# Keeping a quarter of the convolution chunks resident in SBUF across the edge, conv and node stages, and moving the conv scaling to GpSimd

A Trainium2 kernel in raw Bass, reviewed for correctness before it was run.

## The reference

~~~python
import numpy as np
import jax
import jax.numpy as jnp
def _softmax(x, axis=-1):
    return jax.nn.softmax(x, axis=axis)
def _gelu(x):
    return jax.nn.gelu(x, approximate=True)
def _silu(x):
    return jax.nn.silu(x)
def _sigmoid(x):
    return jax.nn.sigmoid(x)
def _layernorm(x, axis=-1, eps=1e-05):
    m = jnp.mean(x, axis=axis, keepdims=True)
    v = jnp.var(x, axis=axis, keepdims=True)
    return (x - m) / jnp.sqrt(v + eps)
def _scatter_add(tgt, idx, src, axis=0):
    return tgt.at[idx].add(src)
def _segment_sum(src, seg, n):
    return jax.ops.segment_sum(src, seg, n)
kernel_name = 'mk_gnn_resnorm_d2_gnn_r32_0ab05b'
def setup_inputs(seed: int=0):
    np.random.seed(seed)
    _w = jnp.asarray
    def _rec_inputs():
        import jax
        import jax.numpy as jnp
        _gk = jax.random.key(seed)
        x = -0.000202 + 1 * jax.random.normal(jax.random.fold_in(_gk, 1), (50000, 128), jnp.float32)
        src = jax.random.randint(jax.random.fold_in(_gk, 2), (50000,), 0, 50000, jnp.int32)
        dst = jnp.minimum((50000 * jax.random.uniform(jax.random.fold_in(_gk, 3), (50000,)) ** 2.0).astype(jnp.int32), 49999)
        _o = jnp.argsort(dst, stable=True)
        src = src[_o]
        dst = dst[_o]
        return (x, src, dst)
    x, src, dst = _rec_inputs()
    def _L0_gnn_setup():
        import jax, jax.numpy as jnp
        import numpy as np
        N_NODES = 50000
        N_EDGES = 18750
        D_IN = 128
        D_OUT = 128
        BN_EPS = 1e-05
        key = jax.random.key(seed)
        ks = jax.random.split(key, 6)
        X = jax.random.normal(ks[0], (N_NODES, D_IN), dtype=jnp.float32)
        W = jax.random.normal(ks[1], (D_IN, D_OUT), dtype=jnp.float32) * (1.0 / np.sqrt(D_IN))
        Wres = jax.random.normal(ks[2], (D_IN, D_OUT), dtype=jnp.float32) * (1.0 / np.sqrt(D_IN))
        gamma = jnp.ones((D_OUT,), dtype=jnp.float32)
        beta = jnp.zeros((D_OUT,), dtype=jnp.float32)
        src = jax.random.randint(ks[3], (N_EDGES,), 0, N_NODES, dtype=jnp.int32)
        dst = jax.random.randint(ks[4], (N_EDGES,), 0, N_NODES, dtype=jnp.int32)
        return {'X': X, 'W': W, 'Wres': Wres, 'gamma': gamma, 'beta': beta, 'src': src, 'dst': dst}
    _L0_gnn_all = _L0_gnn_setup()
    _L0_gnn_in = {k: v for k, v in _L0_gnn_all.items() if k in ('W', 'Wres', 'gamma', 'beta')}
    del _L0_gnn_all
    def _L1_gnn_setup():
        import jax, jax.numpy as jnp
        import numpy as np
        N = 50000
        E = 25000
        D = 128
        L = 2
        EPS = 1e-05
        def _layer_norm(y, g, b):
            mu = jnp.mean(y, axis=-1, keepdims=True)
            var = jnp.mean((y - mu) ** 2, axis=-1, keepdims=True)
            return (y - mu) * jax.lax.rsqrt(var + EPS) * g + b
        key = jax.random.key(seed)
        ks = jax.random.split(key, 16)
        x = jax.random.normal(ks[0], (N, D), dtype=jnp.float32)
        edge_index = jax.random.randint(ks[1], (2, E), 0, N, dtype=jnp.int64)
        s = 1.0 / np.sqrt(D)
        s2 = 1.0 / np.sqrt(2 * D)
        return {'x': x, 'edge_index': edge_index, 'W_enc': jax.random.normal(ks[2], (D, D), jnp.float32) * s, 'b_enc': jnp.zeros((D,), jnp.float32), 'msg_W1': jax.random.normal(ks[3], (L, D, 2 * D), jnp.float32) * s2, 'msg_b1': jnp.zeros((L, D), jnp.float32), 'msg_W2': jax.random.normal(ks[4], (L, D, D), jnp.float32) * s, 'msg_b2': jnp.zeros((L, D), jnp.float32), 'upd_W': jax.random.normal(ks[5], (L, D, 2 * D), jnp.float32) * s2, 'upd_b': jnp.zeros((L, D), jnp.float32), 'ln_g': jnp.ones((L, D), jnp.float32), 'ln_b': jnp.zeros((L, D), jnp.float32), 'W_out': jax.random.normal(ks[6], (D, D), jnp.float32) * s, 'b_out': jnp.zeros((D,), jnp.float32)}
    _L1_gnn_all = _L1_gnn_setup()
    _L1_gnn_in = {k: v for k, v in _L1_gnn_all.items() if k in ('W_enc', 'b_enc', 'msg_W1', 'msg_b1', 'msg_W2', 'msg_b2', 'upd_W', 'upd_b', 'ln_g', 'ln_b', 'W_out', 'b_out')}
    del _L1_gnn_all
    return {'x': x, 'src': src, 'dst': dst, 'L0_gnn_W': _L0_gnn_in['W'], 'L0_gnn_Wres': _L0_gnn_in['Wres'], 'L0_gnn_gamma': _L0_gnn_in['gamma'], 'L0_gnn_beta': _L0_gnn_in['beta'], 'L1_gnn_W_enc': _L1_gnn_in['W_enc'], 'L1_gnn_b_enc': _L1_gnn_in['b_enc'], 'L1_gnn_msg_W1': _L1_gnn_in['msg_W1'], 'L1_gnn_msg_b1': _L1_gnn_in['msg_b1'], 'L1_gnn_msg_W2': _L1_gnn_in['msg_W2'], 'L1_gnn_msg_b2': _L1_gnn_in['msg_b2'], 'L1_gnn_upd_W': _L1_gnn_in['upd_W'], 'L1_gnn_upd_b': _L1_gnn_in['upd_b'], 'L1_gnn_ln_g': _L1_gnn_in['ln_g'], 'L1_gnn_ln_b': _L1_gnn_in['ln_b'], 'L1_gnn_W_out': _L1_gnn_in['W_out'], 'L1_gnn_b_out': _L1_gnn_in['b_out']}
def reference(x, src, dst, L0_gnn_W, L0_gnn_Wres, L0_gnn_gamma, L0_gnn_beta, L1_gnn_W_enc, L1_gnn_b_enc, L1_gnn_msg_W1, L1_gnn_msg_b1, L1_gnn_msg_W2, L1_gnn_msg_b2, L1_gnn_upd_W, L1_gnn_upd_b, L1_gnn_ln_g, L1_gnn_ln_b, L1_gnn_W_out, L1_gnn_b_out):
    import jax
    import jax.numpy as jnp
    def _L0_gnn_ref(X, W, Wres, gamma, beta, src, dst):
        import jax, jax.numpy as jnp
        import numpy as np
        N_NODES = 50000
        N_EDGES = 18750
        D_IN = 128
        D_OUT = 128
        BN_EPS = 1e-05
        N = X.shape[0]
        ones_e = jnp.ones(src.shape[0], dtype=X.dtype)
        deg_out = jnp.clip(jax.ops.segment_sum(ones_e, src, num_segments=N), 1.0)
        deg_in = jnp.clip(jax.ops.segment_sum(ones_e, dst, num_segments=N), 1.0)
        norm_src = jax.lax.rsqrt(deg_out)[:, None]
        norm_dst = jax.lax.rsqrt(deg_in)[:, None]
        h = X * norm_src
        agg = jax.ops.segment_sum(h[src], dst, num_segments=N)
        agg = agg * norm_dst
        gX = jax.nn.relu(agg @ W)
        gX = gX + jax.nn.relu(X @ Wres)
        mean = jnp.mean(gX, axis=0)
        var = jnp.mean(jnp.square(gX - mean), axis=0)
        out = gamma * (gX - mean) * jax.lax.rsqrt(var + BN_EPS) + beta
        return out
    def _L1_gnn_ref(x, edge_index, W_enc, b_enc, msg_W1, msg_b1, msg_W2, msg_b2, upd_W, upd_b, ln_g, ln_b, W_out, b_out):
        import jax, jax.numpy as jnp
        import numpy as np
        N = 50000
        E = 25000
        D = 128
        L = 2
        EPS = 1e-05
        def _layer_norm(y, g, b):
            mu = jnp.mean(y, axis=-1, keepdims=True)
            var = jnp.mean((y - mu) ** 2, axis=-1, keepdims=True)
            return (y - mu) * jax.lax.rsqrt(var + EPS) * g + b
        h = x @ W_enc.T + b_enc
        row, col = (edge_index[0], edge_index[1])
        n_layers = msg_W1.shape[0]
        for l in range(n_layers):
            m = jnp.concatenate([h[row], h[col]], axis=-1)
            m = jax.nn.relu(m @ msg_W1[l].T + msg_b1[l])
            m = m @ msg_W2[l].T + msg_b2[l]
            agg = jax.ops.segment_sum(m, col, num_segments=h.shape[0])
            upd = jnp.concatenate([h, agg], axis=-1) @ upd_W[l].T + upd_b[l]
            h = _layer_norm(h + upd, ln_g[l], ln_b[l])
        return h @ W_out.T + b_out
    edge_index = jnp.stack([src, dst])
    x = _layernorm(x + _L0_gnn_ref(x, L0_gnn_W, L0_gnn_Wres, L0_gnn_gamma, L0_gnn_beta, src, dst), axis=-1)
    x = _layernorm(x + _L1_gnn_ref(x, edge_index, L1_gnn_W_enc, L1_gnn_b_enc, L1_gnn_msg_W1, L1_gnn_msg_b1, L1_gnn_msg_W2, L1_gnn_msg_b2, L1_gnn_upd_W, L1_gnn_upd_b, L1_gnn_ln_g, L1_gnn_ln_b, L1_gnn_W_out, L1_gnn_b_out), axis=-1)
    return x
_drawn_inputs = setup_inputs
def setup_inputs(seed=0):
    import zlib
    import numpy as np
    out = dict(_drawn_inputs(seed))
    spreads = {'L0_gnn_gamma': (1.0, 0.2),
     'L0_gnn_beta': (0.0, 0.1),
     'L1_gnn_b_enc': (0.0, 0.1),
     'L1_gnn_msg_b1': (0.0, 0.1),
     'L1_gnn_msg_b2': (0.0, 0.1),
     'L1_gnn_upd_b': (0.0, 0.1),
     'L1_gnn_ln_g': (1.0, 0.2),
     'L1_gnn_ln_b': (0.0, 0.1),
     'L1_gnn_b_out': (0.0, 0.1)}
    factors = {}
    for name, (base, spread) in spreads.items():
        noise = np.random.default_rng([zlib.crc32(name.encode()), seed]).standard_normal(out[name].shape)
        drawn = base * np.exp(spread * noise) if base else spread * noise
        out[name] = jnp.asarray(drawn.astype(out[name].dtype))
    for name, factor in factors.items():
        out[name] = (out[name] * factor).astype(out[name].dtype)
    return out
~~~

## The kernel before

This version passed the check below.

Parts that the change does not touch are left out, as marked.

~~~python
from contextlib import ExitStack
import concourse.bass as bass
from concourse import mybir
F32, F16, I32 = mybir.dt.float32, mybir.dt.float16, mybir.dt.int32
ALU, ACT, AX = mybir.AluOpType, mybir.ActivationFunctionType, mybir.AxisListType
P = 128
N, E, D, L = 50000, 50000, 128, 2
J = 4
CH = P * J
NC = -(-N // CH)
NPAD = NC * CH
LAST = (N - (NC - 1) * CH) // J
COLS = NC * J
TP = 392
EFULL = E // TP
EREST = E - EFULL * TP
ESPLIT = EFULL // 16 * 16
SG = 8
SNG = TP // SG
HI, HP, LO = 25, 32, 16
QT = TP // 4
NCHUNK = TP // J
S = 2 * TP
NB = S // 4
RE = 64
RC = 8
RG = 4
HR, QR, BEHIND = 3, 3, 2
XR = 4
DB, DR = 4, 3
SHARE = 4
PRE = 48
W = P + J
EW = -(-NCHUNK // 3)
EPS = 1e-5
class Mem:
    def semaphore(self, nc, name):
        self.sems.append(nc.alloc_semaphore(self.tag + name))
        return self.sems[-1]
def chunk(table, c):
    return table[bass.ds(c * CH, CH), :].rearrange("(p j) d -> p (j d)", j=J)
def chunk_rows(table, c):
    if is_last(c):
        return table[c * CH:N, :].rearrange("(p j) d -> p (j d)", j=J)
    return chunk(table, c)
def each_chunk(eng, ring, body):
    turns = (NC - 1) // ring
    for b in range(ring):
# ... lines 49 to 58 left out
def parts(c):
    return LAST if is_last(c) else P
def slot_uses(ring, b):
    return len(range(b, NC, ring))
def finish_degrees(nc, m, dve, k, ps_hist, s_root):
    nc.vector.tensor_scalar(m.norm[:, k, :], ps_hist[:, 0:COLS], 1.0, None, ALU.max).then_inc(s_root, 1)
    dve.wait_ge(s_root, 2)
    nc.vector.reciprocal(m.norm[:, k, :], m.norm[:, k, :])
def rank_stage(nc, m, a):
    with ExitStack() as ctx:
        sem = lambda n: m.semaphore(nc, n)
        sb = lambda n, s, d=F32: ctx.enter_context(nc.sbuf_tensor(m.tag + n, s, d))
        pb = lambda n, k: ctx.enter_context(nc.psum_tensor(m.tag + n, [P, k, 512], F32))
# ... lines 72 to 96 left out
        with nc.Block() as block:
# ... lines 98 to 108 left out
            @block.gpsimd
            def _(pool):
                nc.gpsimd.iota(iota_f[:], pattern=[[1, COLS]], base=0, channel_multiplier=0,
                               allow_small_or_imprecise_dtypes=True).then_inc(s_iota, 1)
# ... lines 113 to 329 left out
def place_stage(nc, m, x):
    R = 4
    with ExitStack() as ctx:
        sem = lambda n: m.semaphore(nc, n)
        sb = lambda n, s, d=F32: ctx.enter_context(nc.sbuf_tensor(m.tag + n, s, d))
        pb = lambda n: ctx.enter_context(nc.psum_tensor(m.tag + n, [P, 512], F32))
# ... lines 336 to 439 left out
def plan_stage(nc, m):
    K = TP // 4
    with ExitStack() as ctx:
        sem = lambda n: m.semaphore(nc, n)
        sb = lambda n, s, d=F32: ctx.enter_context(nc.sbuf_tensor(m.tag + n, s, d))
        pb = lambda n, k: ctx.enter_context(nc.psum_tensor(m.tag + n, [P, k, 512], F32))
# ... lines 446 to 471 left out
        with nc.Block() as block:
# ... lines 473 to 613 left out
            def _(pe):
# ... lines 615 to 654 left out
                R = S // 7
# ... lines 656 to 660 left out
            def _(act):
                R = S // 7
# ... lines 663 to 668 left out
def edge_stage(nc, m, table, table_q, agg, degrees, x=None):
    F = P + 1 if degrees else P
    AW = W if degrees else P
    AR = 3 if degrees else QR
    where = (lambda j: (j // 2) * 512 + (j % 2) * W) if degrees else (lambda j: j * P)
    with ExitStack() as ctx:
        sem = lambda n: m.semaphore(nc, n)
        sb = lambda n, s, d=F32: ctx.enter_context(nc.sbuf_tensor(m.tag + n, s, d))
        pb = lambda n, k, b=2: ctx.enter_context(nc.psum_tensor(m.tag + n, [P, b, k], F32))
# ... lines 678 to 700 left out
        with nc.Block() as block:
            @block.sync
            def _(sp):
                if not degrees:
                    for c in range(RC):
                        sp.dma_start(q_ring[:, c * CH:(c + 1) * CH], chunk(table_q, turn_back(c))).then_inc(s_q[0] if c else s_q_first, 16)
                    sp.wait_ge(s_q_first, 16)
                    sp.sem_inc(s_n, 1)
# ... lines 709 to 715 left out
                for c in range(NCHUNK):
# ... lines 717 to 720 left out
                    if degrees:
                        sp.dma_start(agg[to * P:(to + 1) * P, :], acc[:, at * J * W:(at + 1) * J * W]).then_inc(s_out[c % 2], 16)
                        sp.dma_start(m.deg[:, 1, to * J:(to + 1) * J], acc[:, at * J * W:(at + 1) * J * W].rearrange("p (j w) -> p j w", w=W)[:, :, D],
                                     allow_slow_non_contiguous=True).then_inc(s_out[c % 2], 16)
                    else:
                        sp.dma_start(agg[to * P:(to + 1) * P, :], acc[:, at * CH:(at + 1) * CH]).then_inc(s_out[c % 2], 16)
                        if c + RC < NCHUNK:
                            sp.dma_start(q_ring[:, at * CH:(at + 1) * CH], chunk(table_q, turn_back(c + RC))).then_inc(s_q[c % 2], 16)
                    if c >= 1:
                        landed(c - 1)
                landed(NCHUNK - 1)
            @block.gpsimd
            def _(pool):
                if degrees:
                    pool.sem_inc(s_prow, first)
                def landed(g):
                    pool.wait_ge(s_row[g % RG], 64 * (g // RG + 1 - first // RG))
                    pool.sem_inc(s_prow, 1)
                for g in range(first, NCHUNK):
                    if g >= RE // 4:
                        k = g - RE // 4
                        if k % 24 == 0:
                            ends = load(mybir.EngineType.Pool, m.tile_end[0:1, k // 3:k // 3 + 8])
                        pool.wait_ge(s_seg if degrees else s_pq, third(ends, k))
                        pool.sem_inc(s_go, 1)
                    for j in range(4):
                        e = 4 * g + j
                        nc.gpsimd.indirect_dma_start(
                            out=ring[:, e % RE * W:e % RE * W + P], out_offset=None, in_=table[:, :],
                            in_offset=bass.IndirectOffsetOnAxis(ap=m.esrc[:, e:e + 1], axis=0)).then_inc(s_row[g % RG], 16)
                    if g >= first + RG - 2:
                        landed(g - (RG - 2))
# ... lines 753 to 755 left out
            def _(dve):
# ... lines 757 to 759 left out
                def hot(i):
                    if i >= HR:
                        dve.wait_ge(s_seg, i - HR + 1)
                    nc.vector.tensor_tensor(onehot[:, i % HR, :, :], m.iota[:, 0:P].unsqueeze(1).to_broadcast([P, 4, P]),
                                            m.drel[:, 4 * i:4 * i + 4].unsqueeze(2).to_broadcast([P, 4, P]), ALU.is_equal).then_inc(s_hot_v, 1)
                def chain(i):
                    if i % 8 == 0:
                        slots[0] = load(mybir.EngineType.DVE, m.slots[0:1, i:i + 8])
                    place = [acc[:, bass.ds(slots[0][i % 8] // (1 << (7 + 5 * j)) % 32 * AW, F)] for j in range(4)]
                    for at in place:
                        nc.vector.lower_ap(at)
                    dve.wait_ge(s_seg, i + 1)
                    for j in range(4):
                        s = 4 * i + j
                        to = place[j]
                        if s >= 1:
                            dve.wait_ge(s_chain, s)
                        nc.vector.scalar_tensor_tensor(out=to, in0=to, scalar=m.keep[:, s:s + 1], in1=ps_a[:, i % AR, where(j):where(j) + F],
                                                       op0=ALU.mult, op1=ALU.add).then_inc(s_chain, 1)
                def relu_x(c):
                    dve.wait_ge(s_res, c + 1)
                    if c >= XR:
                        dve.wait_ge(s_kept[c % XR], 16 * (c // XR))
                    nc.vector.tensor_scalar(r_out[:, c % XR, :], ps_r[:, 0, :], 0.0, None, ALU.max).then_inc(s_r, 1)
                lag = 2 if degrees else BEHIND + 1
                for i in range(NB + (lag + 2 if degrees else lag)):
                    if i < NB and (not degrees or i % SHARE == SHARE - 1):
                        hot(i)
                    if lag <= i < NB + lag:
                        chain(i - lag)
                    if degrees and i >= 5 and i % 2 == 1:
                        relu_x((i - 5) // 2)
                if degrees:
                    dve.wait_ge(s_n, RC + NCHUNK)
                    nc.vector.tensor_scalar(m.norm[:, 1, :], m.deg[:, 1, :], 1.0, None, ALU.max).then_inc(s_root, 1)
                    dve.wait_ge(s_root, 2)
                    nc.vector.reciprocal(m.norm[:, 1, :], m.norm[:, 1, :])
            @block.scalar
            def _(act):
                if degrees:
                    def load_x(c):
                        if c >= XR:
                            act.wait_ge(s_flip_x, c - XR + 1)
                        act.dma_start(xin[0:parts(c), c % XR, :], chunk_rows(x, c)).then_inc(s_x[c % XR], 16)
                    def copy_x(c):
                        act.wait_ge(s_flip_x, c + 1)
# ... lines 806 to 808 left out
                    def keep(c):
                        act.wait_ge(s_r, c + 1)
                        act.dma_start(m.table_r[c * P:(c + 1) * P, :], r_out[:, c % XR, :]).then_inc(s_kept[c % XR], 16)
                    def hot_a(i):
                        if i >= HR:
# ... lines 814 to 816 left out
                        act.wait_ge(s_gap, 4 * (i - i // SHARE) + 4)
                        nc.scalar.activation(onehot[:, i % HR, :, :], onehot[:, i % HR, :, :], ACT.Relu, bias=m.one[:], scale=-1.0).then_inc(s_hot, 1)
                    for c in range(XR):
                        load_x(c)
                    for i in range(2 * NC + 7):
                        if i < NB and i % SHARE != SHARE - 1:
                            hot_a(i)
                        if i % 2 == 1:
                            if 0 <= (i - 3) // 2 < NC:
                                copy_x((i - 3) // 2)
                            if XR <= (i + 3) // 2 < NC:
                                load_x((i + 3) // 2)
                        elif i >= 8:
                            keep((i - 8) // 2)
                    for b in range(XR):
                        act.wait_ge(s_kept[b], 16 * slot_uses(XR, b))
                    act.wait_ge(s_root, 1)
                    nc.scalar.activation(m.norm[:, 1, :], m.norm[:, 1, :], ACT.Sqrt).then_inc(s_root, 1)
                else:
                    def load_drel(g):
                        if g >= DR:
                            act.wait_ge(s_turned, 2 * DB * (g - DR + 1))
                        act.dma_start(d_ring[:, g % DR, :], m.table_d[0:1, g * DB * CH:(g + 1) * DB * CH].to_broadcast([P, DB * CH])).then_inc(s_d[g % DR], 16)
                    def turn(i):
                        g = i // DB
                        if i % DB == 0:
                            if g + DR - 1 < NB // DB:
                                load_drel(g + DR - 1)
# ... lines 845 to 847 left out
                        to = turned[:, i % QR, :]
                        nc.scalar.activation(to, d_ring[:, g % DR, i % DB * CH:(i % DB + 1) * CH], ACT.Abs, bias=m.minus_lane[:]).then_inc(s_turned, 1)
                        act.wait_ge(s_turned, 2 * i + 1)
                        nc.scalar.activation(to, to, ACT.Relu, bias=m.one[:], scale=-1.0).then_inc(s_turned, 1)
                    for g in range(DR - 1):
                        load_drel(g)
# ... lines 854 to 863 left out
            def _(pe):
# ... lines 865 to 911 left out
                def flip_x(c):
                    pe.wait_ge(s_x[c % XR], 16 * (c // XR + 1))
                    if c >= 1:
                        pe.wait_ge(s_x_t, c)
# ... lines 916 to 918 left out
                def product_x(c):
                    pe.wait_ge(s_x_t, c + 1)
                    if c >= 1:
                        pe.wait_ge(s_r, c)
                    nc.tensor.matmul(ps_r[:, 0, :], m.wres[:], x_t[:, c % 2, :], start=True, stop=True).then_inc(s_res, 1)
                def batch(i):
                    if degrees:
# ... lines 926 to 928 left out
                            flip_x(i // 2)
                        if i % 2 == 1 and i >= 3:
                            product_x((i - 3) // 2)
                        return
                    if i < NB:
                        fetch(i)
                    if i >= BEHIND:
                        segment(i - BEHIND)
                    if i < NB:
                        combine(i)
                for i in range(NB + 2):
                    batch(i)
RING = 4
def pipelined(eng, steps):
    lags = [lag for _, lag in steps]
    first = -(-(RING + max(lags)) // RING)
    end = (NC - 1 + min(lags)) // RING
    def straight(steps_from, steps_to):
        for s in range(steps_from, steps_to):
            for body, lag in steps:
                c = s - lag
                if 0 <= c < NC:
                    body(c, c % RING, c // RING)
    straight(0, RING * first)
    with eng.Fori(first, end) as i:
        for b in range(RING):
            for body, lag in steps:
                body(i * RING + (b - lag), (b - lag) % RING, i + (b - lag) // RING)
    straight(RING * end, NC + max(lags))
def reused(c, ring):
    return not (isinstance(c, int) and c < ring)
def conv_stage(nc, m):
    with ExitStack() as ctx:
        sem = lambda n: m.semaphore(nc, n)
        sb = lambda n, ring=2: ctx.enter_context(nc.sbuf_tensor(m.tag + n, [P, ring, CH], F32))
        pb = lambda n: ctx.enter_context(nc.psum_tensor(m.tag + n, [P, 2, CH], F32))
        r_in, g_t = (sb(n, RING) for n in ("r_in", "g_t"))
        sum_a = ctx.enter_context(nc.sbuf_tensor(m.tag + "sum_a", [P, RING, J * W], F32))
        agg, agg_t = (sb(n) for n in ("agg", "agg_t"))
        ps_a, ps_g = (pb(n) for n in ("ps_a", "ps_g"))
        s_sa, s_r, s_store = ([sem(f"{n}{b}") for b in range(RING)] for n in ("s_sa", "s_r", "s_store"))
        s_agg, s_flip_a, s_agg_t, s_conv, s_g, s_stat = (sem(n) for n in ("s_agg", "s_flip_a", "s_agg_t", "s_conv", "s_g", "s_stat"))
        rows = lambda t: t.rearrange("p (j d) -> p j d", j=J)
        with nc.Block() as block:
            @block.sync
            def _(sp):
                def load(c, b, turn):
                    if reused(c, RING):
                        sp.wait_ge(s_agg, c - (RING - 1))
                    sp.dma_start(sum_a[:, b, :], m.table_s[bass.ds(c * P, P), :]).then_inc(s_sa[b], 16)
                def load_r(c, b, turn):
                    if reused(c, RING):
                        sp.wait_ge(s_g, c - (RING - 1))
                    sp.dma_start(r_in[:, b, :], m.table_r[bass.ds(c * P, P), :]).then_inc(s_r[b], 16)
                def store(c, b, turn):
                    sp.wait_ge(s_g, c + 1)
                    sp.dma_start(m.table_g[bass.ds(c * P, P), :], g_t[:, b, :]).then_inc(s_store[b], 16)
                pipelined(sp, [(load, 0), (load_r, 1), (store, 5)])
                for b in range(RING):
                    sp.wait_ge(s_store[b], 16 * slot_uses(RING, b))
            @block.vector
            def _(dve):
                wide = lambda b: sum_a[:, b, :].rearrange("p (j w) -> p j w", w=W)
                def scale(c, b, turn):
                    dve.wait_ge(s_sa[b], turn * 16 + 16)
                    if reused(c, 2):
                        dve.wait_ge(s_flip_a, c - 1)
                    nc.vector.tensor_tensor(rows(agg[:, b % 2, :]), wide(b)[:, :, 0:D],
                                            m.norm[:, 1, bass.ds(c * J, J)].unsqueeze(2).to_broadcast([P, J, D]), ALU.mult).then_inc(s_agg, 1)
                def add(c, b, turn):
                    dve.wait_ge(s_conv, c + 1)
                    dve.wait_ge(s_r[b], turn * 16 + 16)
                    if reused(c, RING):
                        dve.wait_ge(s_store[b], turn * 16)
                        dve.wait_ge(s_stat, c - (RING - 1))
                    nc.vector.scalar_tensor_tensor(out=g_t[:, b, :], in0=ps_g[:, b % 2, :], scalar=0.0, in1=r_in[:, b, :],
                                                   op0=ALU.max, op1=ALU.add).then_inc(s_g, 1)
                def stats(c, b, turn):
                    dve.wait_ge(s_g, c + 1)
                    if is_last(c):
                        for j in range(J):
                            last = nc.vector.bn_stats(m.stats[:, c + j, :], g_t[:, b, j * P:j * P + LAST])
                    else:
                        last = nc.vector.bn_stats(m.stats[:, bass.ds(c, 1), :].rearrange("p o s -> p (o s)"), g_t[:, b, :])
                    last.then_inc(s_stat, 1)
                pipelined(dve, [(scale, 0), (add, 2), (stats, 3)])
            @block.scalar
            def _(act):
                def copy_agg(c, b, turn):
                    act.wait_ge(s_flip_a, c + 1)
                    if reused(c, 2):
                        act.wait_ge(s_conv, c - 1)
                    nc.scalar.copy(agg_t[:, b % 2, :], ps_a[:, b % 2, :]).then_inc(s_agg_t, 1)
                pipelined(act, [(copy_agg, 0)])
            @block.tensor
            def _(pe):
                def flip(c, b, turn):
                    pe.wait_ge(s_agg, c + 1)
                    if reused(c, 2):
                        pe.wait_ge(s_agg_t, c - 1)
                    for j in range(J):
                        last = nc.tensor.transpose(ps_a[:, b % 2, j * P:(j + 1) * P], agg[:, b % 2, j * P:(j + 1) * P], m.ident[:])
                    last.then_inc(s_flip_a, 1)
                def product(c, b, turn):
                    pe.wait_ge(s_agg_t, c + 1)
                    if reused(c, 2):
                        pe.wait_ge(s_g, c - 1)
                    nc.tensor.matmul(ps_g[:, b % 2, :], m.w0[:], agg_t[:, b % 2, :], start=True, stop=True).then_inc(s_conv, 1)
                pipelined(pe, [(flip, 0), (product, 1)])
def node_stage(nc, m, x, out, layer):
    conv, final = layer < 0, layer == L - 1
    nxt = layer + 1
    with ExitStack() as ctx:
        sem = lambda n: m.semaphore(nc, n)
        sems = lambda n: [sem(f"{n}{b}") for b in range(RING)]
        sb = lambda n, ring=RING: ctx.enter_context(nc.sbuf_tensor(m.tag + n, [P, ring, CH], F32))
        small = lambda n, k: ctx.enter_context(nc.sbuf_tensor(m.tag + n, [P, 2, J, k], F32))
        one = lambda n, k: ctx.enter_context(nc.sbuf_tensor(m.tag + n, [P, k], F32))
        pbank = lambda n, k: ctx.enter_context(nc.psum_tensor(m.tag + n, [P, k, CH], F32))
# ... lines 1048 to 1064 left out
             "s_z_t", "s_proj", "s_out_p", "s_out_q", "s_extra_m", "s_extra", "s_added", "s_flip_x", "s_v", "s_stat2", "s_aggr2",
             "s_std2", "s_rstd2", "s_res", "s_go"))
        rows = lambda t: t.rearrange("p (j d) -> p j d", j=J)
        over_j = lambda t: t.unsqueeze(1).to_broadcast([P, J, D])
        with nc.Block() as block:
            @block.sync
            def _(sp):
                if conv:
                    sp.wait_ge(s_pad, 1)
                def load(c, b, turn):
                    if reused(c, RING):
                        sp.wait_ge(s_sum, c - (RING - 1))
                    sp.dma_start(in_a[:, b, :], (m.table_g if conv else m.table_t)[bass.ds(c * P, P), :]).then_inc(s_a[b], 16)
                    if conv:
                        if reused(c, RING):
                            sp.wait_ge(s_y, c - (RING - 1))
                        sp.dma_start(in_x[0:parts(c), b, :], chunk_rows(x, c)).then_inc(s_x[b], 16)
                    else:
                        sp.dma_start(in_z[:, b, :], m.table_z[layer][bass.ds(c * P, P), :]).then_inc(s_z[b], 16)
                def load_x1(c, b, turn):
                    if reused(c, RING):
                        sp.wait_ge(s_proj, c - (RING - 1))
                    sp.dma_start(in_x[:, b, :], m.table_z[0][bass.ds(c * P, P), :]).then_inc(s_x[b], 16)
                def store(c, b, turn):
                    if final:
                        sp.wait_ge(s_res, c * J + J)
                        sp.dma_start(chunk_rows(out, c), res[0:parts(c), b, :]).then_inc(s_store["r"][b], 16)
                        return
                    sp.wait_ge(s_z_t, c + 1)
                    sp.dma_start(m.table_z[nxt][bass.ds(c * P, P), :], z_t[:, b, :]).then_inc(s_store["z"][b], 16)
                    sp.wait_ge(s_out_p, c + 1)
                    sp.dma_start(chunk(m.table_p[nxt], c), p_out[:, b, :]).then_inc(s_store["p"][b], 16)
                pipelined(sp, [(load, 0)] + ([(load_x1, 4), (store, 11)] if final else [(store, 7)]))
                for b in range(RING):
                    for k in ("r",) if final else ("z", "p"):
                        sp.wait_ge(s_store[k][b], 16 * slot_uses(RING, b))
            @block.gpsimd
            def _(pool):
                def add_bias(c, b, turn):
                    pool.wait_ge(s_x[b], turn * 16 + 16)
                    nc.gpsimd.tensor_tensor(rows(in_x[:, b, :]), rows(in_x[:, b, :]), over_j(bias[:]), ALU.add).then_inc(s_added, 1)
                def make_extra(c, b, turn):
                    if reused(c, RING):
                        pool.wait_ge(s_y, c - (RING - 1))
                    nc.gpsimd.tensor_tensor(rows(extra[:, b, :]), over_j(m.ub2[:, layer, :]),
                                            m.deg[:, 1, bass.ds(c * J, J)].unsqueeze(2).to_broadcast([P, J, D]), ALU.mult).then_inc(s_extra_m, 1)
                    pool.wait_ge(s_extra_m, c + 1)
                    nc.gpsimd.tensor_tensor(rows(extra[:, b, :]), rows(extra[:, b, :]), over_j(m.bu[:, layer, :]), ALU.add).then_inc(s_extra, 1)
                if conv:
                    pool.wait_ge(s_bias, 2)
                    pipelined(pool, [(add_bias, 0)])
                else:
                    pipelined(pool, [(make_extra, 0)])
            @block.scalar
            def _(act):
# ... lines 1120 to 1122 left out
                def root(mv, rstd, s_aggr, s_std, s_done):
                    def body(c, b, turn):
                        act.wait_ge(s_aggr, c * J + J)
                        if reused(c, 2):
# ... lines 1127 to 1129 left out
                def norm_y(c, b, turn):
                    act.wait_ge(s_shift if conv else s_rstd, c + 1)
                    if reused(c, RING):
                        act.wait_ge(s_flip_z, c - (RING - 1))
                    for j in range(J):
                        src, dst = y[:, b, j * D:(j + 1) * D], z[:, b, j * D:(j + 1) * D]
                        if conv:
                            nc.scalar.activation(dst, src, ACT.Identity, scale=rstd[:, b % 2, j, :], bias=shift[:, b % 2, j, :]).then_inc(s_norm, 1)
                        else:
                            nc.scalar.activation(dst, src, ACT.Copy, scale=rstd[:, b % 2, j, :]).then_inc(s_norm, 1)
                def norm_v(c, b, turn):
                    act.wait_ge(s_rstd2, c + 1)
                    if reused(c, RING):
                        act.wait_ge(s_store["r"][b], turn * 16)
                    for j in range(J):
                        nc.scalar.activation(res[:, b, j * D:(j + 1) * D], v[:, b, j * D:(j + 1) * D], ACT.Copy,
                                             scale=rstd2[:, b % 2, j, :]).then_inc(s_res, 1)
                def copy_z(c, b, turn):
                    act.wait_ge(s_flip_z, c + 1)
                    if reused(c, RING):
                        act.wait_ge(s_proj, c - (RING - 1))
                        if not final:
                            act.wait_ge(s_store["z"][b], turn * 16)
                    nc.scalar.copy(z_t[:, b, :], ps_t[:, b % 2, :]).then_inc(s_z_t, 1)
                def evacuate_q(c, b, turn):
                    act.wait_ge(s_proj, c + 1)
                    if reused(c, RING):
                        act.wait_ge(s_store["q"][b], turn * 16)
                    nc.scalar.copy(q_out[:, b, :], ps_q[:, b % 2, :]).then_inc(s_out_q, 1)
                def store_q(c, b, turn):
                    act.wait_ge(s_out_q, c + 1)
                    act.dma_start(chunk(m.table_q[nxt], c), q_out[:, b, :]).then_inc(s_store["q"][b], 16)
                root_y = root(mv, rstd, s_aggr, s_std, s_norm)
                if final:
                    root_v = root(mv2, rstd2, s_aggr2, s_std2, s_res)
                    pipelined(act, [(norm_y, 4), (norm_v, 9), (root_y, 2), (root_v, 7), (copy_z, 5)])
                else:
                    pipelined(act, [(root_y, 2), (copy_z, 4), (norm_y, 3), (evacuate_q, 5), (store_q, 6)])
                    for b in range(RING):
                        act.wait_ge(s_store["q"][b], 16 * slot_uses(RING, b))
            @block.tensor
            def _(pe):
                part = lambda t, b, j: t[:, b, j * P:(j + 1) * P]
                if conv:
                    pe.wait_ge(s_coef, 7)
                    nc.tensor.matmul(ps_q[:, 0, 0:D], spread[:], m.ident[:], start=True, stop=True).then_inc(s_bias, 1)
                    pe.wait_ge(s_bias, 2)
                def flip(c, b, turn):
                    pe.wait_ge(s_a[b], turn * 16 + 16)
                    if reused(c, 2):
                        pe.wait_ge(s_y, c - 1)
                    for j in range(J):
                        last = nc.tensor.matmul(part(ps_y, b % 2, j), part(in_a, b, j), diag[:], start=True, stop=True)
                    last.then_inc(s_sum, 1)
                def update(c, b, turn):
                    pe.wait_ge(s_a[b], turn * 16 + 16)
                    pe.wait_ge(s_z[b], turn * 16 + 16)
                    if reused(c, 2):
                        pe.wait_ge(s_y, c - 1)
                    for j in range(J):
                        to = part(ps_y, b % 2, j)
                        nc.tensor.matmul(to, part(in_a, b, j), m.uw[:, layer, :], start=True, stop=False)
                        last = nc.tensor.matmul(to, part(in_z, b, j), m.wproj[:, layer, 2 * D:3 * D], start=False, stop=True)
                    last.then_inc(s_sum, 1)
                def flip_z(c, b, turn):
                    pe.wait_ge(s_norm, c * J + J)
                    if reused(c, 2):
# ... lines 1197 to 1199 left out
                    last.then_inc(s_flip_z, 1)
                def project(c, b, turn):
                    pe.wait_ge(s_z_t, c + 1)
                    if final:
                        pe.wait_ge(s_x[b], turn * 16 + 16)
                    if reused(c, 2):
                        pe.wait_ge(s_v if final else s_out_q, c - 1)
                        if not final:
                            pe.wait_ge(s_out_p, c - 1)
                    for j in range(J):
                        if final:
                            nc.tensor.matmul(part(ps_q, b % 2, j), part(in_x, b, j), m.ident[:], start=True, stop=False)
                            last = nc.tensor.matmul(part(ps_q, b % 2, j), part(z_t, b, j), m.wout[:], start=False, stop=True)
                        else:
                            nc.tensor.matmul(part(ps_q, b % 2, j), part(z_t, b, j), m.wproj[:, nxt, D:2 * D], start=True, stop=True)
                            last = nc.tensor.matmul(part(ps_p, b % 2, j), part(z_t, b, j), m.wproj[:, nxt, 0:D], start=True, stop=True)
                    last.then_inc(s_proj, 1)
                if conv:
                    pipelined(pe, [(flip, 1), (flip_z, 4), (project, 5)])
                elif final:
                    pipelined(pe, [(flip_z, 5), (update, 1), (project, 6)])
                else:
                    pipelined(pe, [(flip_z, 4), (update, 1), (project, 5)])
            @block.vector
            def _(dve):
                if conv:
                    links = [0]
                    def link(ins):
                        links[0] += 1
                        ins.then_inc(s_coef, 1)
                        dve.wait_ge(s_coef, links[0])
# ... lines 1231 to 1242 left out
                def make_y(c, b, turn):
                    dve.wait_ge(s_sum, c + 1)
                    dve.wait_ge(s_added if conv else s_extra, c + 1)
                    if reused(c, RING):
                        dve.wait_ge(s_norm, c * J - J * (RING - 1))
                    nc.vector.tensor_tensor(y[:, b, :], ps_y[:, b % 2, :], in_x[:, b, :] if conv else extra[:, b, :], ALU.add).then_inc(s_y, 1)
                def make_v(c, b, turn):
                    dve.wait_ge(s_proj, c + 1)
                    if reused(c, RING):
                        dve.wait_ge(s_res, c * J - J * (RING - 1))
                    nc.vector.tensor_tensor(rows(v[:, b, :]), rows(ps_q[:, b % 2, :]), over_j(m.bout[:]), ALU.add).then_inc(s_v, 1)
                def statistics(src, st, ready, s_stat, c, b):
                    dve.wait_ge(ready, c + 1)
                    for j in range(J):
                        nc.vector.bn_stats(st[:, b % 2, j, :], src[:, b, j * D:(j + 1) * D]).then_inc(s_stat, 1)
                def moments(st, mv, s_stat, s_aggr, c, b):
                    dve.wait_ge(s_stat, c * J + J)
                    dve.sem_inc(s_go, 1)
                    for j in range(J):
# ... lines 1262 to 1265 left out
                def offset_y(c, b, turn):
# ... lines 1267 to 1269 left out
                    nc.vector.scalar_tensor_tensor(out=shift[:, b % 2, :, :], in0=mv[:, b % 2, :, 0:1], scalar=-1.0, in1=rstd[:, b % 2, :, :],
                                                   op0=ALU.mult, op1=ALU.mult).then_inc(s_shift, 1)
                stats_y = lambda c, b, turn: statistics(y, st, s_y, s_stat, c, b)
                moments_y = lambda c, b, turn: moments(st, mv, s_stat, s_aggr, c, b)
# ... lines 1274 to 1277 left out
                def evacuate_p(c, b, turn):
                    dve.wait_ge(s_proj, c + 1)
                    if reused(c, RING):
                        dve.wait_ge(s_store["p"][b], turn * 16)
                    nc.vector.tensor_tensor(rows(p_out[:, b, :]), rows(ps_p[:, b % 2, :]), over_j(m.bp[:, nxt, :]), ALU.add).then_inc(s_out_p, 1)
                if final:
                    pipelined(dve, [(invert_y, 3), (invert_v, 8), (make_y, 1), (make_v, 6), (stats_y, 1), (stats_v, 6), (moments_y, 1), (moments_v, 6)])
# ... lines 1285 to 1288 left out
def build(nc, a, out):
    m = Mem()
    table = lambda n, r, w: nc.dram_tensor(n, [r, w], F32, kind="Internal").ap()
# ... lines 1292 to 1295 left out
    m.table_d = nc.dram_tensor("table_d", [1, S * P], F16, kind="Internal").ap()
    m.table_s, m.table_t = table("table_s", NC * P, J * W), table("table_t", NC * P, CH)
    with ExitStack() as ctx:
        sb = lambda n, s, d=F32: ctx.enter_context(nc.sbuf_tensor(n, s, d))
# ... lines 1300 to 1314 left out
        m.stats = sb("stats", [P, NC - 1 + J, 6])
        m.nat, m.w2, m.wenc = sb("nat", [P, 9, P]), sb("w2", [P, L, P]), sb("wenc", [P, P])
        m.cols, m.rows = sb("cols", [P, 10]), sb("rows", [P, 5, P])
        def stage(name, make, *args):
            m.tag, m.sems = name + "_", []
            make(nc, m, *args)
            nc.clear_and_free_semaphores(m.sems)
            nc.all_engine_barrier()
        stage("rank", rank_stage, a)
        m.ring = sb("ring", [P, RE * W])
        stage("place", place_stage, a["x"])
        stage("plan", plan_stage)
        stage("edges", edge_stage, m.table_h, None, m.table_s, True, a["x"])
        stage("conv", conv_stage)
        stage("nodes", node_stage, a["x"], out, -1)
        for l in range(L):
            stage(f"edges{l}", edge_stage, m.table_p[l], m.table_q[l], m.table_t, False)
            stage(f"nodes{l}", node_stage, a["x"], out, l)
def kernel(**inputs):
    import numpy as np
    import concourse.bacc as bacc
    from concourse.bass_utils import run_bass_kernel_spmd as run
    nc = bacc.Bacc("TRN2", target_bir_lowering=False, num_devices=1)
    arrays, a = {}, {}
    for name, value in inputs.items():
        value = np.ascontiguousarray(value)
        arrays[f"in_{name}"] = value
        a[name] = nc.dram_tensor(f"in_{name}", value.shape, mybir.dt.from_np(value.dtype), kind="ExternalInput").ap()
    out = nc.dram_tensor("out_0", (N, D), F32, kind="ExternalOutput").ap()
# ... lines 1344 to 1346 left out
~~~

## The change

Chunks whose index is a multiple of four no longer travel through `table_r` and `table_g`. Their residual product is written by the edge stage into a resident buffer `m.held`, summed in place by the conv stage, and read from there by the first node stage. This removes DMA traffic for 25 of the 98 chunks. The degree scaling in `conv_stage` moves from VectorE to GpSimd behind a four-deep `agg` ring, and the PE program of the first node stage is fully unrolled so that its slices of `m.held` are static.

~~~diff
--- before.py
+++ after.py
@@ -26,8 +26,10 @@
 RC = 8
 RG = 4
 HR, QR, BEHIND = 3, 3, 2
 XR = 4
+HELD = 0
+RING = 4
 DB, DR = 4, 3
 SHARE = 4
 PRE = 48
 W = P + J
@@ -777,11 +779,12 @@
                         nc.vector.scalar_tensor_tensor(out=to, in0=to, scalar=m.keep[:, s:s + 1], in1=ps_a[:, i % AR, where(j):where(j) + F],
                                                        op0=ALU.mult, op1=ALU.add).then_inc(s_chain, 1)
                 def relu_x(c):
                     dve.wait_ge(s_res, c + 1)
-                    if c >= XR:
+                    if c >= XR and c % RING != HELD:
                         dve.wait_ge(s_kept[c % XR], 16 * (c // XR))
-                    nc.vector.tensor_scalar(r_out[:, c % XR, :], ps_r[:, 0, :], 0.0, None, ALU.max).then_inc(s_r, 1)
+                    to = m.held[:, c // RING * CH:(c // RING + 1) * CH] if c % RING == HELD else r_out[:, c % XR, :]
+                    nc.vector.tensor_scalar(to, ps_r[:, 0, :], 0.0, None, ALU.max).then_inc(s_r, 1)
                 lag = 2 if degrees else BEHIND + 1
                 for i in range(NB + (lag + 2 if degrees else lag)):
                     if i < NB and (not degrees or i % SHARE == SHARE - 1):
                         hot(i)
@@ -825,12 +828,13 @@
                             if 0 <= (i - 3) // 2 < NC:
                                 copy_x((i - 3) // 2)
                             if XR <= (i + 3) // 2 < NC:
                                 load_x((i + 3) // 2)
-                        elif i >= 8:
+                        elif i >= 8 and (i - 8) // 2 % RING != HELD:
                             keep((i - 8) // 2)
                     for b in range(XR):
-                        act.wait_ge(s_kept[b], 16 * slot_uses(XR, b))
+                        if b != HELD:
+                            act.wait_ge(s_kept[b], 16 * slot_uses(XR, b))
                     act.wait_ge(s_root, 1)
                     nc.scalar.activation(m.norm[:, 1, :], m.norm[:, 1, :], ACT.Sqrt).then_inc(s_root, 1)
                 else:
                     def load_drel(g):
@@ -937,25 +941,26 @@
                     if i < NB:
                         combine(i)
                 for i in range(NB + 2):
                     batch(i)
-RING = 4
+def held(m, turn):
+    return m.held[:, bass.ds(turn * CH, CH)]
+def straight(steps, steps_from, steps_to):
+    for s in range(steps_from, steps_to):
+        for body, lag in steps:
+            c = s - lag
+            if 0 <= c < NC:
+                body(c, c % RING, c // RING)
 def pipelined(eng, steps):
     lags = [lag for _, lag in steps]
     first = -(-(RING + max(lags)) // RING)
     end = (NC - 1 + min(lags)) // RING
-    def straight(steps_from, steps_to):
-        for s in range(steps_from, steps_to):
-            for body, lag in steps:
-                c = s - lag
-                if 0 <= c < NC:
-                    body(c, c % RING, c // RING)
-    straight(0, RING * first)
+    straight(steps, 0, RING * first)
     with eng.Fori(first, end) as i:
         for b in range(RING):
             for body, lag in steps:
                 body(i * RING + (b - lag), (b - lag) % RING, i + (b - lag) // RING)
-    straight(RING * end, NC + max(lags))
+    straight(steps, RING * end, NC + max(lags))
 def reused(c, ring):
     return not (isinstance(c, int) and c < ring)
 def conv_stage(nc, m):
     with ExitStack() as ctx:
@@ -963,9 +968,9 @@
         sb = lambda n, ring=2: ctx.enter_context(nc.sbuf_tensor(m.tag + n, [P, ring, CH], F32))
         pb = lambda n: ctx.enter_context(nc.psum_tensor(m.tag + n, [P, 2, CH], F32))
         r_in, g_t = (sb(n, RING) for n in ("r_in", "g_t"))
         sum_a = ctx.enter_context(nc.sbuf_tensor(m.tag + "sum_a", [P, RING, J * W], F32))
-        agg, agg_t = (sb(n) for n in ("agg", "agg_t"))
+        agg, agg_t = sb("agg", RING), sb("agg_t")
         ps_a, ps_g = (pb(n) for n in ("ps_a", "ps_g"))
         s_sa, s_r, s_store = ([sem(f"{n}{b}") for b in range(RING)] for n in ("s_sa", "s_r", "s_store"))
         s_agg, s_flip_a, s_agg_t, s_conv, s_g, s_stat = (sem(n) for n in ("s_agg", "s_flip_a", "s_agg_t", "s_conv", "s_g", "s_stat"))
         rows = lambda t: t.rearrange("p (j d) -> p j d", j=J)
@@ -976,43 +981,53 @@
                     if reused(c, RING):
                         sp.wait_ge(s_agg, c - (RING - 1))
                     sp.dma_start(sum_a[:, b, :], m.table_s[bass.ds(c * P, P), :]).then_inc(s_sa[b], 16)
                 def load_r(c, b, turn):
+                    if b == HELD:
+                        return
                     if reused(c, RING):
                         sp.wait_ge(s_g, c - (RING - 1))
                     sp.dma_start(r_in[:, b, :], m.table_r[bass.ds(c * P, P), :]).then_inc(s_r[b], 16)
                 def store(c, b, turn):
+                    if b == HELD:
+                        return
                     sp.wait_ge(s_g, c + 1)
                     sp.dma_start(m.table_g[bass.ds(c * P, P), :], g_t[:, b, :]).then_inc(s_store[b], 16)
                 pipelined(sp, [(load, 0), (load_r, 1), (store, 5)])
                 for b in range(RING):
-                    sp.wait_ge(s_store[b], 16 * slot_uses(RING, b))
+                    if b != HELD:
+                        sp.wait_ge(s_store[b], 16 * slot_uses(RING, b))
+            @block.gpsimd
+            def _(pool):
+                wide = lambda b: sum_a[:, b, :].rearrange("p (j w) -> p j w", w=W)
+                def scale(c, b, turn):
+                    pool.wait_ge(s_sa[b], turn * 16 + 16)
+                    if reused(c, RING):
+                        pool.wait_ge(s_flip_a, c - (RING - 1))
+                    nc.gpsimd.tensor_tensor(rows(agg[:, b, :]), wide(b)[:, :, 0:D],
+                                            m.norm[:, 1, bass.ds(c * J, J)].unsqueeze(2).to_broadcast([P, J, D]), ALU.mult).then_inc(s_agg, 1)
+                pipelined(pool, [(scale, 0)])
             @block.vector
             def _(dve):
-                wide = lambda b: sum_a[:, b, :].rearrange("p (j w) -> p j w", w=W)
-                def scale(c, b, turn):
-                    dve.wait_ge(s_sa[b], turn * 16 + 16)
-                    if reused(c, 2):
-                        dve.wait_ge(s_flip_a, c - 1)
-                    nc.vector.tensor_tensor(rows(agg[:, b % 2, :]), wide(b)[:, :, 0:D],
-                                            m.norm[:, 1, bass.ds(c * J, J)].unsqueeze(2).to_broadcast([P, J, D]), ALU.mult).then_inc(s_agg, 1)
                 def add(c, b, turn):
                     dve.wait_ge(s_conv, c + 1)
-                    dve.wait_ge(s_r[b], turn * 16 + 16)
-                    if reused(c, RING):
-                        dve.wait_ge(s_store[b], turn * 16)
-                        dve.wait_ge(s_stat, c - (RING - 1))
-                    nc.vector.scalar_tensor_tensor(out=g_t[:, b, :], in0=ps_g[:, b % 2, :], scalar=0.0, in1=r_in[:, b, :],
+                    if b != HELD:
+                        dve.wait_ge(s_r[b], turn * 16 + 16)
+                        if reused(c, RING):
+                            dve.wait_ge(s_store[b], turn * 16)
+                            dve.wait_ge(s_stat, c - (RING - 1))
+                    to = held(m, turn) if b == HELD else g_t[:, b, :]
+                    nc.vector.scalar_tensor_tensor(out=to, in0=ps_g[:, b % 2, :], scalar=0.0, in1=to if b == HELD else r_in[:, b, :],
                                                    op0=ALU.max, op1=ALU.add).then_inc(s_g, 1)
                 def stats(c, b, turn):
                     dve.wait_ge(s_g, c + 1)
                     if is_last(c):
                         for j in range(J):
                             last = nc.vector.bn_stats(m.stats[:, c + j, :], g_t[:, b, j * P:j * P + LAST])
                     else:
-                        last = nc.vector.bn_stats(m.stats[:, bass.ds(c, 1), :].rearrange("p o s -> p (o s)"), g_t[:, b, :])
+                        last = nc.vector.bn_stats(m.stats[:, bass.ds(c, 1), :].rearrange("p o s -> p (o s)"), held(m, turn) if b == HELD else g_t[:, b, :])
                     last.then_inc(s_stat, 1)
-                pipelined(dve, [(scale, 0), (add, 2), (stats, 3)])
+                pipelined(dve, [(add, 0), (stats, 1)])
             @block.scalar
             def _(act):
                 def copy_agg(c, b, turn):
                     act.wait_ge(s_flip_a, c + 1)
@@ -1026,9 +1041,9 @@
                     pe.wait_ge(s_agg, c + 1)
                     if reused(c, 2):
                         pe.wait_ge(s_agg_t, c - 1)
                     for j in range(J):
-                        last = nc.tensor.transpose(ps_a[:, b % 2, j * P:(j + 1) * P], agg[:, b % 2, j * P:(j + 1) * P], m.ident[:])
+                        last = nc.tensor.transpose(ps_a[:, b % 2, j * P:(j + 1) * P], agg[:, b, j * P:(j + 1) * P], m.ident[:])
                     last.then_inc(s_flip_a, 1)
                 def product(c, b, turn):
                     pe.wait_ge(s_agg_t, c + 1)
                     if reused(c, 2):
@@ -1073,9 +1088,10 @@
                     sp.wait_ge(s_pad, 1)
                 def load(c, b, turn):
                     if reused(c, RING):
                         sp.wait_ge(s_sum, c - (RING - 1))
-                    sp.dma_start(in_a[:, b, :], (m.table_g if conv else m.table_t)[bass.ds(c * P, P), :]).then_inc(s_a[b], 16)
+                    if not (conv and b == HELD):
+                        sp.dma_start(in_a[:, b, :], (m.table_g if conv else m.table_t)[bass.ds(c * P, P), :]).then_inc(s_a[b], 16)
                     if conv:
                         if reused(c, RING):
                             sp.wait_ge(s_y, c - (RING - 1))
                         sp.dma_start(in_x[0:parts(c), b, :], chunk_rows(x, c)).then_inc(s_x[b], 16)
@@ -1174,13 +1190,15 @@
                     pe.wait_ge(s_coef, 7)
                     nc.tensor.matmul(ps_q[:, 0, 0:D], spread[:], m.ident[:], start=True, stop=True).then_inc(s_bias, 1)
                     pe.wait_ge(s_bias, 2)
                 def flip(c, b, turn):
-                    pe.wait_ge(s_a[b], turn * 16 + 16)
+                    if b != HELD:
+                        pe.wait_ge(s_a[b], turn * 16 + 16)
                     if reused(c, 2):
                         pe.wait_ge(s_y, c - 1)
                     for j in range(J):
-                        last = nc.tensor.matmul(part(ps_y, b % 2, j), part(in_a, b, j), diag[:], start=True, stop=True)
+                        g = m.held[:, turn * CH + j * P:turn * CH + (j + 1) * P] if b == HELD else part(in_a, b, j)
+                        last = nc.tensor.matmul(part(ps_y, b % 2, j), g, diag[:], start=True, stop=True)
                     last.then_inc(s_sum, 1)
                 def update(c, b, turn):
                     pe.wait_ge(s_a[b], turn * 16 + 16)
                     pe.wait_ge(s_z[b], turn * 16 + 16)
@@ -1214,9 +1232,9 @@
                             nc.tensor.matmul(part(ps_q, b % 2, j), part(z_t, b, j), m.wproj[:, nxt, D:2 * D], start=True, stop=True)
                             last = nc.tensor.matmul(part(ps_p, b % 2, j), part(z_t, b, j), m.wproj[:, nxt, 0:D], start=True, stop=True)
                     last.then_inc(s_proj, 1)
                 if conv:
-                    pipelined(pe, [(flip, 1), (flip_z, 4), (project, 5)])
+                    straight([(flip, 1), (flip_z, 4), (project, 5)], 0, NC + 5)
                 elif final:
                     pipelined(pe, [(flip_z, 5), (update, 1), (project, 6)])
                 else:
                     pipelined(pe, [(flip_z, 4), (update, 1), (project, 5)])
@@ -1323,11 +1341,12 @@
         stage("rank", rank_stage, a)
         m.ring = sb("ring", [P, RE * W])
         stage("place", place_stage, a["x"])
         stage("plan", plan_stage)
-        stage("edges", edge_stage, m.table_h, None, m.table_s, True, a["x"])
-        stage("conv", conv_stage)
-        stage("nodes", node_stage, a["x"], out, -1)
+        with nc.sbuf_tensor("held", [P, slot_uses(RING, HELD) * CH], F32) as m.held:
+            stage("edges", edge_stage, m.table_h, None, m.table_s, True, a["x"])
+            stage("conv", conv_stage)
+            stage("nodes", node_stage, a["x"], out, -1)
         for l in range(L):
             stage(f"edges{l}", edge_stage, m.table_p[l], m.table_q[l], m.table_t, False)
             stage(f"nodes{l}", node_stage, a["x"], out, l)
 def kernel(**inputs):
~~~

## The check

The check is the build for the chip, then a run in the instruction-level simulator with its race detector on. The run must end, and the outputs must be finite and agree with the reference within bounds. The ways it can end:

A. it passes
B. a data race: two accesses to the same memory (SBUF, PSUM or DRAM) that nothing orders, a PSUM bank conflict among them
C. a semaphore race: a wait that different increments can meet, or an increment or clear that is not ordered with a wait and can change what the wait sees
D. deadlock or hang: instructions wait on each other for ever, whether the build finds the cycle, the simulator stops, or the run times out
E. NaN or inf turns up in an output or on the way
F. wrong values: finite, but they differ from the reference by more than the check allows
G. a read of memory that was never written or still holds another tile's data, or an access out of bounds
H. the build refuses the kernel: no space, an operand or instruction that the hardware rules do not allow, or a check of the builder such as low-precision accumulation
I. the chip stops the program with an error

## The review, before the run

**Held indices.** NC is 98, so HELD=0 takes chunks 0, 4, …, 96. `slot_uses(RING, HELD)` is 25 and the buffer has 25·512 columns. The largest slice is 24·512 to 25·512, which is inside. The partial chunk 97 has `b`=1, so the `is_last` branch of `stats` still reads `g_t`, which is written.

**Edge stage.**
- `relu_x` writes either `m.held` or `r_out`. Its `s_r` increment is unconditional, so `product_x` still sees every count.
- `keep` is skipped for exactly the held chunks. The `s_kept[c % XR]` waits and the final waits skip slot 0 alike, so no wait lacks increments.
- For slots 1 to 3, chunk c still waits for `16 * (c // XR)`.
- PE waits for `s_r` 97 and ScalarE for 98, so every held write is observed before the stage barrier.
- `copy_x` has lines left out. The old `keep` trailed it by about three chunks, too far to protect the two-deep `x_t`, so its protection must be its own wait.

**Conv, GpSimd.**
- `scale` waits on `s_sa[b]` at `turn * 16 + 16`. It reuses an `agg` slot after `s_flip_a >= c - 3`, which means flip(c-4) is done; that fits a ring of four. PE now indexes `agg[:, b, ...]` to match.
- SP reloads `sum_a` after `s_agg >= c - 3`, now counted by GpSimd.
- The operands are SBUF only. `make_extra` already uses the same broadcast and dynamic slice on GpSimd.

**Conv, VectorE.**
- The lags (0, 1) give a straight part 0–7, a loop over 8–95 and a tail 96–98. Every add and every stats runs once.
- In the loop, stats with lag 1 reaches slot 0 at b=1 with `turn` = i, the right held column.
- In-place `in1=to`, `out=to` is an exact alias in one instruction.
- `stats` waits for `s_g >= c + 1`.
- Held adds skip `s_store` and `s_stat`. Their destinations are distinct columns, so there is no reuse.
- For other slots, `s_stat >= c - 3` is met by stats(c-4), earlier in program order.
- `r_in[:, 0]` and `g_t[:, 0]` are neither written nor read.

**Conv, deadlock.** add(c) needs load_r(c) and store(c-4), both at SP step c+1. Before them stands only load(c+1), which wants scale(c-3). product(c) needs add(c-2). No cycle appears.

**Node stage.**
- `load` skips the `in_a` DMA for slot 0, and `flip` skips the matching `s_a[0]` wait. `update` waits on `s_a`, but only in other layers, which load every slot.
- `flip` reads `m.held[:, turn * CH + j * P:...]`, transposed as `in_a` was.
- flip(0) no longer waits for a load, but PE has already passed `s_coef` 7 and `s_bias` 2, which should cover `diag`.
- `straight(..., 0, NC + 5)` runs to step 102, which is project(97). The counts equal the old ones.

**Lifetime.** The `with` block covers exactly the three stages. `stage` ends with an all-engine barrier, which orders reuse of the space by `edges0`.

**Space.** This is the least certain point, because some allocations are left out.
- `held` takes 50 KiB per partition and `m.ring` 33 KiB.
- The conv-layer node stage should have about seven 8 KiB rings, 56 KiB.
- The persistent tensors, those left out included, take about 57 KiB.
- The sum is just under 200 KiB, below the roughly 208 KiB that the Trainium skill's SBUF page gives as usable. If all node-stage rings were allocated unconditionally, it would exceed the limit.

**Numerics.** The products and sums are the same fp32 operations, and GpSimd multiplies in fp32.

The place that deserves least trust is the SBUF total in `nodes` for the conv layer, followed by the dynamic `held` slices in the VectorE loop. Dynamic operands are already used in `chain` and for `m.stats`.

A 84%, B 4%, C 1%, D 2%, E 1%, F 2%, G 1%, H 5%, I 0%.

Forecast: A.

## The result

The version passed the check. It also gave the right result on a Trainium2 chip.

## Which parts matter

Each of these was run through the same check:

- the change without its part at lines 984 to 1014 (from `sp.wait_ge(s_g, c + 1)`) of the kernel before: deadlocked ("DeadlockException: Deadlock detected! / simulate(): machine quiescent with 6 timeline(s) still parked — deadlock: /   core 0 I-34549: parked on SemWait { wait: SyncWait { sync_type: semaphore, id: 116, ant_name: Some("conv_s_g"), wait_mode: sem_ge_imm, wait_value: Some(1), wait_reg: None }, receive_overhead_ns: 0 }")
- the change without its part at lines 1030 to 1178 (from `last = nc.tensor.transpose(ps_a[:, b % 2, j * P:(j + 1) * P], agg[:, b`) of the kernel before: failed with a data race ("RaceCondition: Single-core race (core 0) / WRITE(conv_agg) without proper synchronization with prior op READ(conv_agg) which is PE instruction #4994, but this WRITE is only synchronized with PE instructions through #4988. / Prior Instruction I-34992 :  PE Matmult wait:S[conv_s_agg_t]>=1 out=[dt.float32@conv_ps_a_set:[[1024, 128], [1, 128]]] in=[dt.float32@ident_set:[[128, 128], [1, 128]], dt.float32@conv_agg_set:[[2048, 128], [1, 128]]] start_tensor_calc=True stop_tensor_calc=True is_transpose=True tile_size=(128, 128) tile_position=(0, 0) ")

## Why

The change holds because each skipped transfer lost its producer and its consumer together, and each count that other engines use stayed whole.

**`r_in` in `conv_stage`.** `load_r` returns for `b == HELD`, so `s_r[0]` is never raised. On VectorE, `add` puts `dve.wait_ge(s_r[b], turn * 16 + 16)` under `if b != HELD:` and takes the residual from `held(m, turn)`.

The first run breaks this pair. With lines 984 to 1014 restored, `load_r` still skips slot 0, but the old `add` waits for it.
- SP reaches load_r(0) at step 1 and issues nothing. At step 5 it reaches store(0), which the restored code does not skip, and waits for `s_g` to reach 1.
- VectorE runs scale(0), scale(1) and scale(2), then add(0), the instruction that would raise `s_g`. It stops at `s_r[0]` >= 16, which nothing raises.
- PE runs through product(1) and then stops at flip(3), which needs scale(3). So product(2) is not reached, and the printed wait on `conv_s_g` with value 1 fits SP at store(0).

This is a missing increment rather than a circular wait.

**The `agg` ring.** GpSimd writes `agg[:, b, :]` and waits for `s_flip_a` at `c - (RING - 1)`, so flip(c-4) must be done. That protects the slot only if PE reads `agg[:, b, ...]` as well.

The second run restores `b % 2` on the PE side and gets a race on `conv_agg`.
- The reported read waits for `conv_s_agg_t` >= 1, which is `c - 1` for flip(2). That flip would now read slot 0.
- The next write of slot 0 is scale(4), whose only wait on PE is `s_flip_a` >= 1, that is flip(0).
- The numbers agree: after the last transpose of flip(0) come four transposes of flip(1) and one matmul of product(0), so the first transpose of flip(2) is the sixth PE instruction, as #4994 is after #4988.

In the full change flip(2) reads slot 2, so of the flips scale(4) needs to follow only flip(0).

**Counts.** `s_r` in the edge stage and `s_g` in conv still rise once per chunk, held or not, so waits such as `sp.wait_ge(s_g, c - (RING - 1))` keep their meaning. The per-slot semaphores `s_kept`, `s_r[b]`, `s_store[b]` and `s_a[b]` are skipped on both sides for slot 0. A final wait left on `s_store[0]` would never be met (not run).

**Held slices.** In the VectorE loop `add` has lag 0, so slot 0 has `turn` = i. `stats` has lag 1 and meets slot 0 at b = 1, again with `turn` = i. The 25 uses write distinct columns, so held adds need neither `s_store` nor `s_stat`. `stats` keeps `dve.wait_ge(s_g, c + 1)`.

**Node stage.** `flip` reads `m.held` at static offsets, because `straight(..., 0, NC + 5)` gives integer turns. Its last step, 102, is project(97). The barrier in `stage`, reached after other engines have waited for these accesses through `s_r`, `s_g` and `s_sum`, orders the held writes of one stage before the reads of the next, and PE's reads of `held` before `edges0` reuses the space.

**Not settled.** The first run also put `scale` back on VectorE, writing `agg[:, b % 2, :]` while PE reads `agg[:, b, ...]`, so it does not test the `s_r` pair alone, though the hang follows from that pair. The second run left out the conv transpose, the `in_a` load skip and the `s_a` wait skip together, and stopped in conv. It says nothing of the node-stage pair. The edge-stage skips and the lifetime of `held` were not tested apart. The pass shows that the SBUF allocations fit, but not by how much.

## On a chip

The version also gave the right result on a Trainium2 chip, so what stays open includes other timings than those of the runs. `add` followed by `stats` is one place to look: the Trainium skill's page "VectorE: DVE Perf Modes" says that VectorE's drain does not make a same-engine read after write safe and that a semaphore does, and the code has `dve.wait_ge(s_g, c + 1)` there.

## The review in hindsight

The forecast was right. One deciding step was the `agg` ring: "It reuses an `agg` slot after `s_flip_a >= c - 3`, which means flip(c-4) is done; that fits a ring of four. PE now indexes `agg[:, b, ...]` to match." The second run fails on exactly that match once it is undone.

There is a real gap. The review lists "Held adds skip `s_store` and `s_stat`" and says in the deadlock paragraph that "add(c) needs load_r(c)", but for held chunks `load_r` returns at once. It never states that the `s_r[b]` wait is skipped as well, and the first run deadlocks for want of that. It does not mention the skipped final wait on `s_store[0]` in conv either. The guard `if b != HELD:` in `add` would have closed the point in one line.

The SBUF total was named as least certain with an estimate. The passing build shows that it fits.

## What to carry to other kernels

When some chunks stop using a transfer, pair every dropped semaphore increment with its dropped wait, in loop bodies and in final drains; the run that kept the skipped `load_r` but restored the old `add` deadlocked. When a ring grows, check that the writer's index, the reader's index and the distance in the reuse wait all use the new depth; a reader left on `b % 2` raced with a writer on a ring of four. Counters shared by all chunks should still rise once per chunk, so that waits written as `c + 1` or `c - 3` keep their meaning.
